# Retiled first-trip logit steps, a rearranged SBUF overlay of the count buffers and first-layer ring, earlier logit prefetch, and feature negation moved to ScalarE

A Trainium2 kernel in raw Bass, reviewed for correctness before it was run.

## The reference

~~~python
import numpy as np
import jax
import jax.numpy as jnp
def _softmax(x, axis=-1):
    return jax.nn.softmax(x, axis=axis)
def _gelu(x):
    return jax.nn.gelu(x, approximate=True)
def _silu(x):
    return jax.nn.silu(x)
def _sigmoid(x):
    return jax.nn.sigmoid(x)
def _layernorm(x, axis=-1, eps=1e-05):
    m = jnp.mean(x, axis=axis, keepdims=True)
    v = jnp.var(x, axis=axis, keepdims=True)
    return (x - m) / jnp.sqrt(v + eps)
def _scatter_add(tgt, idx, src, axis=0):
    return tgt.at[idx].add(src)
def _segment_sum(src, seg, n):
    return jax.ops.segment_sum(src, seg, n)
kernel_name = 'mk_gnn_ffn_d1_gnn_r8_9b7e7c'
def setup_inputs(seed: int=0):
    np.random.seed(seed)
    _w = jnp.asarray
    def _rec_inputs():
        import jax
        import jax.numpy as jnp
        _gk = jax.random.key(seed)
        x = -0.0001126 + 1 * jax.random.normal(jax.random.fold_in(_gk, 1), (1250, 768), jnp.float32)
        _s = jax.random.randint(jax.random.fold_in(_gk, 2), (10000,), 0, 1250, jnp.int32)
        _d = jax.random.randint(jax.random.fold_in(_gk, 3), (10000,), 0, 1250, jnp.int32)
        _loop = jnp.arange(1250, dtype=jnp.int32)
        src = jnp.concatenate([_s, _d, _loop])
        dst = jnp.concatenate([_d, _s, _loop])
        _o = jnp.argsort(dst, stable=True)
        src = src[_o]
        dst = dst[_o]
        return (x, src, dst)
    x, src, dst = _rec_inputs()
    def _L0_gnn_setup():
        import jax, jax.numpy as jnp
        import numpy as np
        N_NODES = 1250
        NEG_SLOPE = 0.2
        EPS = 1e-16
        def gat_layer(x, W, att_src, att_dst, bias, src, dst, heads, out_ch, concat):
            n = x.shape[0]
            h = (x @ W.T).reshape(n, heads, out_ch)
            a_src = jnp.einsum('nhc,hc->nh', h, att_src)
            a_dst = jnp.einsum('nhc,hc->nh', h, att_dst)
            e = a_src[src] + a_dst[dst]
            e = jax.nn.leaky_relu(e, NEG_SLOPE)
            m = jax.ops.segment_max(e, dst, num_segments=n)
            ex = jnp.exp(e - m[dst])
            denom = jax.ops.segment_sum(ex, dst, num_segments=n)
            alpha = ex / (denom[dst] + EPS)
            msg = alpha[:, :, None] * h[src]
            out = jax.ops.segment_sum(msg, dst, num_segments=n)
            if concat:
                out = out.reshape(n, heads * out_ch)
            else:
                out = out.mean(axis=1)
            return out + bias
        key = jax.random.key(seed)
        ks = jax.random.split(key, 12)
        x = jax.random.normal(ks[0], (N_NODES, 768), dtype=jnp.float32)
        edge_index = jax.random.randint(ks[1], (2, 20000), 0, N_NODES, dtype=jnp.int64)
        s1 = 1.0 / np.sqrt(768.0)
        W1 = jax.random.normal(ks[2], (8 * 128, 768), dtype=jnp.float32) * s1
        att_src1 = jax.random.normal(ks[3], (8, 128), dtype=jnp.float32) * (1.0 / np.sqrt(128.0))
        att_dst1 = jax.random.normal(ks[4], (8, 128), dtype=jnp.float32) * (1.0 / np.sqrt(128.0))
        b1 = jnp.zeros((8 * 128,), dtype=jnp.float32)
        s2 = 1.0 / np.sqrt(1024.0)
        W2 = jax.random.normal(ks[5], (1 * 768, 1024), dtype=jnp.float32) * s2
        att_src2 = jax.random.normal(ks[6], (1, 768), dtype=jnp.float32) * (1.0 / np.sqrt(768.0))
        att_dst2 = jax.random.normal(ks[7], (1, 768), dtype=jnp.float32) * (1.0 / np.sqrt(768.0))
        b2 = jnp.zeros((768,), dtype=jnp.float32)
        return {'x': x, 'edge_index': edge_index, 'W1': W1, 'att_src1': att_src1, 'att_dst1': att_dst1, 'b1': b1, 'W2': W2, 'att_src2': att_src2, 'att_dst2': att_dst2, 'b2': b2}
    _L0_gnn_all = _L0_gnn_setup()
    _L0_gnn_in = {k: v for k, v in _L0_gnn_all.items() if k in ('W1', 'att_src1', 'att_dst1', 'b1', 'W2', 'att_src2', 'att_dst2', 'b2')}
    del _L0_gnn_all
    def _L0_ffn_setup():
        import jax, jax.numpy as jnp
        import numpy as np
        ATOM = {'vm': 0, 'im': 1, 'cm': 2, 'sc': 3, 'cc': 4}
        TASK_PAIRS = [('vm', 'sc'), ('vm', 'cc'), ('im', 'sc'), ('im', 'cc'), ('cm', 'sc'), ('cm', 'cc')]
        SRC_IDX = np.array([[ATOM[l], ATOM[r]] for l, r in TASK_PAIRS], dtype=np.int32)
        DST_IDX = np.array([[ATOM[r], ATOM[l]] for l, r in TASK_PAIRS], dtype=np.int32)
        NCLS = 6
        NATOMS = 5
        def _l2norm(x, eps=1e-12):
            return x / jnp.clip(jnp.linalg.norm(x, axis=-1, keepdims=True), eps)
        key = jax.random.key(seed)
        ks = jax.random.split(key, 12)
        B, NPATCH, D, H = (64, 197, 768, 384)
        std = 0.02
        x = jax.random.normal(ks[0], (B, NCLS + NPATCH, D), dtype=jnp.float32)
        fc1_w = jax.random.normal(ks[1], (H, D), dtype=jnp.float32) * std
        fc1_b = jnp.zeros((H,), jnp.float32)
        fc2_w = jax.random.normal(ks[2], (D, H), dtype=jnp.float32) * std
        fc2_b = jnp.zeros((D,), jnp.float32)
        gate_pair = jax.random.normal(ks[3], (NCLS, 2, D), dtype=jnp.float32) * std
        atom_in_w = jax.random.normal(ks[4], (NATOMS, H, D), dtype=jnp.float32) * std
        atom_in_b = jax.random.normal(ks[5], (NATOMS, H), dtype=jnp.float32) * std
        atom_out_w = jax.random.normal(ks[6], (NATOMS, D, H), dtype=jnp.float32) * std
        atom_out_b = jax.random.normal(ks[7], (NATOMS, D), dtype=jnp.float32) * std
        balance_bias = jnp.zeros((NCLS, 2), jnp.float32)
        return {'x': x, 'fc1_w': fc1_w, 'fc1_b': fc1_b, 'fc2_w': fc2_w, 'fc2_b': fc2_b, 'gate_pair': gate_pair, 'atom_in_w': atom_in_w, 'atom_in_b': atom_in_b, 'atom_out_w': atom_out_w, 'atom_out_b': atom_out_b, 'balance_bias': balance_bias}
    _L0_ffn_all = _L0_ffn_setup()
    _L0_ffn_in = {k: v for k, v in _L0_ffn_all.items() if k in ('fc1_w', 'fc1_b', 'fc2_w', 'fc2_b', 'gate_pair', 'atom_in_w', 'atom_in_b', 'atom_out_w', 'atom_out_b', 'balance_bias')}
    del _L0_ffn_all
    return {'x': x, 'src': src, 'dst': dst, 'L0_gnn_W1': _L0_gnn_in['W1'], 'L0_gnn_att_src1': _L0_gnn_in['att_src1'], 'L0_gnn_att_dst1': _L0_gnn_in['att_dst1'], 'L0_gnn_b1': _L0_gnn_in['b1'], 'L0_gnn_W2': _L0_gnn_in['W2'], 'L0_gnn_att_src2': _L0_gnn_in['att_src2'], 'L0_gnn_att_dst2': _L0_gnn_in['att_dst2'], 'L0_gnn_b2': _L0_gnn_in['b2'], 'L0_ffn_fc1_w': _L0_ffn_in['fc1_w'], 'L0_ffn_fc1_b': _L0_ffn_in['fc1_b'], 'L0_ffn_fc2_w': _L0_ffn_in['fc2_w'], 'L0_ffn_fc2_b': _L0_ffn_in['fc2_b'], 'L0_ffn_gate_pair': _L0_ffn_in['gate_pair'], 'L0_ffn_atom_in_w': _L0_ffn_in['atom_in_w'], 'L0_ffn_atom_in_b': _L0_ffn_in['atom_in_b'], 'L0_ffn_atom_out_w': _L0_ffn_in['atom_out_w'], 'L0_ffn_atom_out_b': _L0_ffn_in['atom_out_b'], 'L0_ffn_balance_bias': _L0_ffn_in['balance_bias']}
def reference(x, src, dst, L0_gnn_W1, L0_gnn_att_src1, L0_gnn_att_dst1, L0_gnn_b1, L0_gnn_W2, L0_gnn_att_src2, L0_gnn_att_dst2, L0_gnn_b2, L0_ffn_fc1_w, L0_ffn_fc1_b, L0_ffn_fc2_w, L0_ffn_fc2_b, L0_ffn_gate_pair, L0_ffn_atom_in_w, L0_ffn_atom_in_b, L0_ffn_atom_out_w, L0_ffn_atom_out_b, L0_ffn_balance_bias):
    import jax
    import jax.numpy as jnp
    def _L0_gnn_ref(x, edge_index, W1, att_src1, att_dst1, b1, W2, att_src2, att_dst2, b2):
        import jax, jax.numpy as jnp
        import numpy as np
        N_NODES = 1250
        NEG_SLOPE = 0.2
        EPS = 1e-16
        def gat_layer(x, W, att_src, att_dst, bias, src, dst, heads, out_ch, concat):
            n = x.shape[0]
            h = (x @ W.T).reshape(n, heads, out_ch)
            a_src = jnp.einsum('nhc,hc->nh', h, att_src)
            a_dst = jnp.einsum('nhc,hc->nh', h, att_dst)
            e = a_src[src] + a_dst[dst]
            e = jax.nn.leaky_relu(e, NEG_SLOPE)
            m = jax.ops.segment_max(e, dst, num_segments=n)
            ex = jnp.exp(e - m[dst])
            denom = jax.ops.segment_sum(ex, dst, num_segments=n)
            alpha = ex / (denom[dst] + EPS)
            msg = alpha[:, :, None] * h[src]
            out = jax.ops.segment_sum(msg, dst, num_segments=n)
            if concat:
                out = out.reshape(n, heads * out_ch)
            else:
                out = out.mean(axis=1)
            return out + bias
        src, dst = (edge_index[0], edge_index[1])
        h = gat_layer(x, W1, att_src1, att_dst1, b1, src, dst, heads=8, out_ch=128, concat=True)
        h = jax.nn.relu(h)
        out = gat_layer(h, W2, att_src2, att_dst2, b2, src, dst, heads=1, out_ch=768, concat=True)
        return out
    def _L0_ffn_ref(x, fc1_w, fc1_b, fc2_w, fc2_b, gate_pair, atom_in_w, atom_in_b, atom_out_w, atom_out_b, balance_bias):
        import jax, jax.numpy as jnp
        import numpy as np
        ATOM = {'vm': 0, 'im': 1, 'cm': 2, 'sc': 3, 'cc': 4}
        TASK_PAIRS = [('vm', 'sc'), ('vm', 'cc'), ('im', 'sc'), ('im', 'cc'), ('cm', 'sc'), ('cm', 'cc')]
        SRC_IDX = np.array([[ATOM[l], ATOM[r]] for l, r in TASK_PAIRS], dtype=np.int32)
        DST_IDX = np.array([[ATOM[r], ATOM[l]] for l, r in TASK_PAIRS], dtype=np.int32)
        NCLS = 6
        NATOMS = 5
        def _l2norm(x, eps=1e-12):
            return x / jnp.clip(jnp.linalg.norm(x, axis=-1, keepdims=True), eps)
        src = jnp.asarray(SRC_IDX)
        dst = jnp.asarray(DST_IDX)
        D = x.shape[-1]
        H = atom_in_w.shape[1]
        cls_tokens = x[:, :NCLS]
        patch_tokens = x[:, NCLS:]
        patch_out = jax.nn.gelu(patch_tokens @ fc1_w.T + fc1_b, approximate=False) @ fc2_w.T + fc2_b
        gate_in = _l2norm(cls_tokens.astype(jnp.float32))
        gate_w = _l2norm(gate_pair.astype(jnp.float32))
        gate_logits = jnp.einsum('bnd,nrd->bnr', gate_in, gate_w) + balance_bias[None]
        route_probs = jax.nn.softmax(gate_logits, axis=-1)
        chosen_route = jnp.argmax(route_probs, axis=-1)
        hid_all = jax.nn.gelu(jnp.einsum('bnd,ahd->bnah', cls_tokens, atom_in_w) + atom_in_b[None, None], approximate=False)
        sh_pair = hid_all[:, jnp.arange(NCLS)[:, None], src, :]
        route_out_w = atom_out_w[dst.reshape(-1)].reshape(NCLS, 2, D, H)
        route_candidates = jnp.einsum('bnrh,nrdh->bnrd', sh_pair, route_out_w) + atom_out_b[dst][None]
        chosen_w = jnp.take_along_axis(route_probs, chosen_route[..., None], axis=-1)
        chosen_cand = jnp.take_along_axis(route_candidates, chosen_route[:, :, None, None], axis=2)[:, :, 0]
        cls_out = chosen_cand * chosen_w.astype(chosen_cand.dtype)
        return jnp.concatenate([cls_out, patch_out], axis=1)
    edge_index = jnp.stack([src, dst])
    x = x + _L0_gnn_ref(_layernorm(x, axis=-1), edge_index, L0_gnn_W1, L0_gnn_att_src1, L0_gnn_att_dst1, L0_gnn_b1, L0_gnn_W2, L0_gnn_att_src2, L0_gnn_att_dst2, L0_gnn_b2)
    x = x + _L0_ffn_ref(_layernorm(x, axis=-1)[None], L0_ffn_fc1_w, L0_ffn_fc1_b, L0_ffn_fc2_w, L0_ffn_fc2_b, L0_ffn_gate_pair, L0_ffn_atom_in_w, L0_ffn_atom_in_b, L0_ffn_atom_out_w, L0_ffn_atom_out_b, L0_ffn_balance_bias)[0]
    return x
_drawn_inputs = setup_inputs
def setup_inputs(seed=0):
    import zlib
    import numpy as np
    out = dict(_drawn_inputs(seed))
    spreads = {'L0_gnn_b1': (0.0, 0.1),
     'L0_gnn_b2': (0.0, 0.1),
     'L0_ffn_fc1_b': (0.0, 0.334),
     'L0_ffn_fc2_b': (0.0, 0.1),
     'L0_ffn_balance_bias': (0.0, 0.8)}
    factors = {'L0_gnn_att_dst1': 5.077,
     'L0_gnn_att_src2': 7.814,
     'L0_gnn_att_dst2': 64.0,
     'L0_ffn_gate_pair': 64.0,
     'L0_ffn_atom_in_w': 8.0,
     'L0_ffn_atom_in_b': 30.805,
     'L0_ffn_atom_out_w': 8.0,
     'L0_ffn_atom_out_b': 64.0}
    for name, (base, spread) in spreads.items():
        noise = np.random.default_rng([zlib.crc32(name.encode()), seed]).standard_normal(out[name].shape)
        drawn = base * np.exp(spread * noise) if base else spread * noise
        out[name] = jnp.asarray(drawn.astype(out[name].dtype))
    for name, factor in factors.items():
        out[name] = (out[name] * factor).astype(out[name].dtype)
    return out
~~~

## The kernel before

This version passed the check below.

Parts that the change does not touch are left out, as marked.

~~~python
from contextlib import ExitStack
import concourse.bass as bass
from concourse import mybir
F32 = mybir.dt.float32
F32R = mybir.dt.float32r
F16 = mybir.dt.float16
I32 = mybir.dt.int32
ACT = mybir.ActivationFunctionType
ALU = mybir.AluOpType
RMAX = bass.bass_isa.ReduceOp.max
N, D = 1250, 768
H, C = 8, 128
HC = H * C
FH = 384
NE = 21250
NP = 125
NT = N // NP
NG = NT // 2
GW = 2 * NP
CE = 125
NCH = NE // CE
NS = NCH // 2
SUB = 5
NW = NT * SUB
WD = N // NW
TRIP = 3
VISIT = 2 * TRIP - 1
NTRIP = (NCH + VISIT - 1) // VISIT
COLS = 2 * NCH + 4
CLOSE = 16
KD, KC, KF = D // 128, HC // 128, FH // 128
HALF = D // 2
NCLS, NATOM = 6, 5
TOK = 32
QW = D // 4
UNIT0, PIECE = 256, 128
UNITS = [range(0, 8), range(8, NATOM * KF)]
SLOPE = 0.2
EPS = 1e-16
LN_EPS = 1e-5
NORM_EPS = 1e-12
FLOOR = -1e29
LATE = 6
BATCHES = 3 * H // 2
TURNED_BANKS = NG * NG * H
PIECES = [0, 834, 1667, 2500]
RING = 5
PART = 0
FIRST = 8 * NP
FUSED = NT - 2
CENTRED = range(0, FUSED)
ROWT = FUSED - 1
ROWN = ROWT * NP
WH = HC + 2 * H
THIRDS = ((6, 0, 352), (7, 352, 704), (5, 704, WH))
HALVES = ((6, 0, 512), (7, 512, HC))
LAST_HALVES = ((4, 0, 512), (7, 512, HC))
LOGIT0 = HC - 704
TURNED = 256
CUT = 112
ROWS = ((0, CUT), (CUT, NP))
TWO = 16 * len(ROWS)
TBANK = [0, 1, 6, 7, 5]
FIRST_TBANK = [0, 1, 2, 3, 5]
SECOND_TBANK = [6, 0, 1, 5, 3]
T5BANK = [[0, 1, 4, 5, 6]] + [[0, 1, 3, 0, 1]] * (NG - 1)
YBANK = [0, 1, 6]
LAST_YBANK = [(1, 3), (4, 5)]
LAST_UP = [(2, 2, 2), (1, 0, 6)]
COLUMN0 = 256
ATOM_SRC = [(0, 3), (0, 4), (1, 3), (1, 4), (2, 3), (2, 4)]
def ds(start, size):
    return bass.ds(start, size)
def alone(engine):
    engine.nop(nofuse=True)
def freed(engine, semaphore, value):
    if not (isinstance(value, int) and value <= 0):
        engine.wait_ge(semaphore, value)
def at(hh, k, lag):
    kk = k - lag
    return (kk // NG) % 2, kk % NG, 2 * NG * hh + kk, 2 * hh + kk // NG
def batch(hh, k, first):
    if k == NG:
        return 3 * hh, 2 * hh, 0, 0, NT
    if k == NG + LATE // 2:
        return 3 * hh + 1, 2 * hh + 1, 1, 0, LATE
    if k == 0 and not first:
        return 3 * hh + -1, 2 * hh + -1, 1, LATE, NT
    if k == 2 * NG:
        return 3 * hh + 2, 2 * hh + 1, 1, LATE, NT
    return None
def blocks(k, first):
    if first and k < 3:
        return [(2 * k, 2 * k + 1)]
    if first and k == 3:
        return [(6,), (7, 8)]
    if k == 0:
        return [(0,), (1, 2)]
    if k == 2 * NG - 1:
        return [(2 * k + 1,)]
    return [(2 * k + 1, 2 * k + 2)]
def turned_bank(first, step, b):
    return ((FIRST_TBANK, SECOND_TBANK)[step] if first and step < 2 else TBANK)[b]
def last_in(k, b):
    now = turned_bank(True, k, b)
    for b0 in range(5):
        if turned_bank(True, k - 1, b0) == now:
            return b0 + 1
    return None
def down_bank(i, j):
    return 6 if i < NG - 1 else (2, 4)[j]
def gnn_ffn_kernel(nc, x, src_cols, dst_cols, dst_rows, W1, W1T, as1T, ad1T, b1c, W2, W2T, as2T, ad2T,
                   b2, fc1T, fc1b, fc2T, fc2b, gate_pair, atom_inT, atom_inb, atom_outT, atom_outb,
                   balance, out):
    h1_d = nc.dram_tensor("h1_scratch", (N, HC), F32).ap()
    row_d = nc.dram_tensor("src_logit_rows", (H, 2, N), F32).ap()
    lc_d = nc.dram_tensor("log_count_scratch", (N, N), F32).ap()
    rden_d = nc.dram_tensor("reciprocal_scratch", (H, N), F32).ap()
    ctx = ExitStack()
    with ctx:
        def sb(name, shape, dt=F32, where=ctx):
            return where.enter_context(nc.sbuf_tensor(name, shape, dt))
        def sem(name):
            return ctx.enter_context(nc.semaphore(name))
# ... lines 125 to 167 left out
        lo_ctx.close()
        atom_w.append(sb("atom_w2", [128, KD * FH], F32, two_ctx))
        whole = ExitStack()
        gT = sb("gT", [128, KF, GW], F32, whole)
# ... lines 172 to 195 left out
        vm = sb("vm", [2 * NW, 1], F32, early)
        sixteens = sb("sixteens", [1, SUB], F32, early)
        nf = sb("nf", [1, NT, SUB], F32, early)
        st = sb("st", [1, NT], F32, early)
        off = [sb(f"off{i}", [1, NT, SUB], F32, early) for i in range(2)]
        sw = sb("sw", [1, NT, SUB], F32, early)
        need = [sb(f"need{i}", [1, NT, SUB], F32, early) for i in range(4)]
        offw = sb("offw", [1, NT, SUB], F32, early)
        trip = sb("trip", [1, NT], F32, early)
        trip2 = sb("trip2", [1, NT], F32, early)
        run = [sb(f"run{i}", [1, 20], F32, early) for i in range(5)]
        packed = sb("packed", [1, 2 * NT], F32, early)
        early.close()
        LC = sb("LC", [NP, NT, N])
        p1 = ExitStack()
        iota2 = sb("iota2", [CE, SUB * NP, 2], F16, p1)
        gcol = sb("gcol", [CE, COLS], F32, p1)
        r16 = sb("r16", [CE, COLS], F16, p1)
        g16 = [sb(f"g16_{p}", [CE, COLS], F16, p1) for p in range(2)]
        hotk = [sb(f"hotk{w}", [CE, TRIP, NP, 2], F16, p1) for w in range(SUB)]
        hotr = [sb(f"hotr{w}", [CE, TRIP, GW, 2], F16, p1) for w in range(SUB)]
        LCw = [sb(f"LCw{p}", [NP, SUB * GW], F32, p1) for p in range(2)]
        stats = [sb(f"stats{p}", [NP, 2, 6], F32, p1) for p in range(2)]
        mv = [sb(f"mv{p}", [NP, 2], F32, p1) for p in range(2)]
        var = [sb(f"var{p}", [NP, 1], F32, p1) for p in range(2)]
        rstd = sb("rstd", [NP, NT], F32, p1)
        nmr = [sb(f"nmr{p}", [NP, 1], F32, p1) for p in range(2)]
        xin = [sb(f"xin{p}", [NP, D], F32, p1) for p in range(2)]
        xn = [sb("xn0", [NP, D], F32, p1), None]
        w1_hi = sb("w1_hi", [128, KD, WH], F32R, p1)
        whole = ExitStack()
        w1_sb = sb("w1_sb", [128, KD, WH], F32, whole)
        whole.close()
        w1_lo = sb("w1_lo", [128, KD, WH], F32R, p1)
        xn[1] = sb("xn1", [NP, D], F32, p1)
        xT_hi = [sb(f"xT_hi{p}", [128, KD, NP], F32R, p1) for p in range(2)]
        whole = ExitStack()
        xT = [sb(f"xT{p}", [128, KD, NP], F32, whole) for p in range(2)]
        whole.close()
        xT_lo = [sb(f"xT_lo{p}", [128, KD, NP], F32R, p1) for p in range(2)]
        xT_first = sb("xT_first", [128, KD, NP], F32, p1)
        h1st = [sb(f"h1st{p}", [NP, HC], F32, p1) for p in range(2)]
        rows1 = sb("rows1", [H, 2, N], F32, p1)
        early_exp = sb("early_exp", [NP, 1], F32, p1)
        tile_rows = [sb(f"tile_rows{p}", [2 * H, NP], F32, p1) for p in range(2)]
        cols = [sb(f"cols{p}", [NP, 2 * H], F32, p1) for p in range(2)]
        p1.close()
        p3 = ExitStack()
        asb = [sb("asb0", [128, 2, N], F32, p3), None]
        L = [sb(f"L{r}", [NP, N], F32, p3) for r in range(RING)]
        pad_ring = sb("pad_ring", [128, 1240], F32, p3)
        pad_nadh = sb("pad_nadh", [NP, 2 * 16], F32, p3)
        pad_mx = sb("pad_mx", [NP, 2 * 16], F32, p3)
        nm = [sb(f"nm{q}", [NP, NT], F32, p3) for q in range(2)]
        den = [sb(f"den{q}", [NP, NT], F32, p3) for q in range(2)]
        dn = [sb(f"dn{q}", [NP, NT], F32, p3) for q in range(2)]
        rden = [sb(f"rden{q}", [NP, NT], F32, p3) for q in range(2)]
        h1s = [sb(f"h1s{q}", [NP, NT, C], F32, p3) for q in range(2)]
        rrow = sb("rrow", [NT, NP + 3], F32, p3)
        once = ExitStack()
        rdA = [sb(f"rdA{p}", [C, H, NP], F32, once) for p in range(2)]
        once.close()
        asb[1] = sb("asb1", [128, 2, N], F32, p3)
        h1p_hi = [sb(f"h1p_hi{q}", [NP, 2, C], F32R, p3) for q in range(2)]
        h1p_lo = [sb(f"h1p_lo{q}", [NP, 2, C], F32R, p3) for q in range(2)]
        h1p_neg = [sb(f"h1p_neg{q}", [NP, C], F32R, p3) for q in range(2)]
        PT_hi = [sb(f"PT_hi{p}", [NP, 2, GW], F32R, p3) for p in range(2)]
        PT_lo = [sb(f"PT_lo{p}", [NP, GW], F32R, p3) for p in range(2)]
        PT_neg = [sb(f"PT_neg{p}", [NP, GW], F32R, p3) for p in range(2)]
        pad3 = sb("pad3", [128, 140], F32, p3)
        PT = [sb(f"PT{s}", [NP, NT, GW], F32, p3) for s in range(2)]
        once = ExitStack()
        sb("pad_hT", [C, (H - 1) * N], F32, once)
        wrow2 = sb("wrow2", [2, HC], F32, once)
        once.close()
        hT = sb("hT", [C, H, N], F32, p3)
        p3.close()
        p4 = ExitStack()
        w2_ctx = ExitStack()
        w2_hi = sb("w2_hi", [128, KC, D + 2], F32R, w2_ctx)
        w2_ctx.close()
        x2 = [sb(f"x2_{j}", [NP, D], F32, p4) for j in range(2)]
        fc1_sb = sb("fc1_sb", [128, KD, FH], F32, p4)
        whole = ExitStack()
        fc2_sb = sb("fc2_sb", [128, KF, D], F32, whole)
        whole.close()
        fc2_lo = sb("fc2_lo", [128, KF, D], F32R, p4)
        pad5 = sb("pad5", [128, 16], F32, p4)
# ... lines 284 to 322 left out
        bank = [ctx.enter_context(nc.psum_tensor(f"bank{b}", [128, 512], F32)) for b in range(8)]
# ... lines 324 to 385 left out
        def _(sp):
            def load_x(t):
                for a, b in ROWS:
                    sp.dma_start(xin[t % 2][a:b, :], x[t * NP + a:t * NP + b, :]).then_inc(x_in[t % 2], 16)
            def store_lc(t):
                sp.wait_ge(lc_done, t + 1)
                flat = lc_d.rearrange("n m -> (n m)")[t * NP * N:(t + 1) * NP * N]
                for a, b in ROWS:
                    sp.dma_start(flat.rearrange("(w p r) -> p w r", w=SUB, p=NP)[a:b, :, :],
                                 LCw[t % 2][a:b, :].rearrange("p (w r) -> p w r", w=SUB)).then_inc(lc_stored[t % 2], 16)
            def load_lc(t):
                sp.wait_ge(lc_stored[t % 2], TWO * (t // 2 + 1))
                for a, b in ROWS:
                    sp.dma_start(LC[a:b, t, :], lc_d[t * NP + a:t * NP + b, :]).then_inc(lc_in[t // 2], 16)
# ... lines 400 to 427 left out
            def load_features(q, h):
                for a, b in ROWS:
                    sp.dma_start(h1s[q][a:b, :, :], h1_d[:, ds(h * C, C)].rearrange("(s p) c -> p s c", p=NP)[a:b, :, :]
                                 ).then_inc(head_in[q], 16)
            def load_logits(q, h, b):
                c0, c1 = PIECES[b:b + 2]
                row = row_d[ds(h, 1), :, :].rearrange("a b n -> a (b n)")[:, c0:c1]
# ... lines 435 to 442 left out
            for p in range(2):
                sp.wait_ge(h1_stored[p], TWO * (NG - 1))
            sp.wait_ge(xn_ready, NT)
            for a, b in ROWS:
                sp.dma_start(h1s[0][a:b, 0:8, :], h1_d[0:FIRST, 0:C].rearrange("(s p) c -> p s c", p=NP)[a:b, :, :]
                             ).then_inc(head_first, 16)
            sp.wait_ge(h1_stored[0], TWO * NG)
            for a, b in ROWS:
                sp.dma_start(h1s[0][a:b, 8, :], h1_d[FIRST:FIRST + NP, 0:C][a:b, :]).then_inc(head_first, 16)
            store_lc(9)
            load_lc(8)
            for p in range(2):
                sp.wait_ge(h1_stored[p], TWO * NG)
            load_lc(9)
            sp.wait_ge(rows_stored, 32)
            sp.wait_ge(xt_full, NT)
            for b in range(len(PIECES) - 1):
                load_logits(1, 1, b)
            load_features(1, 1)
            sp.wait_ge(wattp, 3)
            sp.dma_start(w2_sb[:, :, 0:D], W2T.rearrange("(k p) n -> p k n", p=128)).then_inc(w2_in, 16)
            def store_reciprocals(m, h, t0, t1):
                sp.wait_ge(rden_rows, m + 1)
                sp.dma_start(rden_d[ds(h, 1), t0 * NP:t1 * NP].rearrange("a (t n) -> (a t) n", t=t1 - t0),
                             rrow[0:t1 - t0, 0:NP]).then_inc(rden_stored, 16)
            def store_even(hh):
                store_reciprocals(3 * hh, 2 * hh, 0, NT)
            def store_odd_first(hh):
                store_reciprocals(3 * hh + 1, 2 * hh + 1, 0, LATE)
            def store_odd_last(hh):
                store_reciprocals(3 * hh + 2, 2 * hh + 1, LATE, NT)
            with sp.Fori(0, H // 2 - 1) as hh:
                for q in range(2):
                    if q == 1:
                        store_odd_first(hh)
                    sp.wait_ge(stt_done, NT * (2 * hh + q) + NT)
                    load_logits(q, 2 * hh + q + 2, 0)
                    (store_even, store_odd_last)[q](hh)
                    for b in range(1, 3):
                        sp.wait_ge(stt_done, NT * (2 * hh + q) + (NT + 2 * b))
                        load_logits(q, 2 * hh + q + 2, b)
                    sp.wait_ge(agg_done, NG * (2 * hh + q) + NG)
                    load_features(q, 2 * hh + q + 2)
            def load_reciprocals(t):
                if t >= 4:
                    sp.wait_ge(scaled, t - 1)
                if t < 2:
                    sp.wait_ge(stt_done, NT * H)
                to = (rdA if t < 2 else rdT)[t % 2]
                sp.dma_start(to[:, :, :], rden_d.rearrange("(a h) n -> a h n", a=1)[:, :, t * NP:(t + 1) * NP]
                             .to_broadcast([C, H, NP])).then_inc(rd_first if t < 2 else rd_in[t % 2], 16)
            store_even(H // 2 - 1)
            store_odd_first(H // 2 - 1)
            sp.wait_ge(rden_stored, 16 * (3 * H // 2 - 1))
            for t in range(2):
                load_reciprocals(t)
            store_odd_last(H // 2 - 1)
            sp.wait_ge(max_done, NT * H)
            sp.wait_ge(rden_stored, 16 * (3 * H // 2))
# ... lines 502 to 504 left out
            for p in range(2):
                sp.wait_ge(lc_stored[p], TWO * NG)
            def lc_load(n):
                if n > 0:
# ... lines 509 to 573 left out
            sp.dma_start(out[N - NP:N - NP + CUT, HALF:D], x2f[1][0:CUT, HALF:D]).then_inc(out_stored[1], 16)
            sp.wait_ge(out_stored[0], TWO * NG)
            sp.wait_ge(out_stored[1], TWO * (NG + 1))
            sp.wait_ge(cls_stored, 16)
        @block.gpsimd
        def _(pool):
# ... lines 580 to 593 left out
            for j in range(2):
                pool.iota(iota2[:, :, j], pattern=[[1, SUB * NP]], base=0, channel_multiplier=0,
                          allow_small_or_imprecise_dtypes=True).then_inc(consts_made, 1)
            pool.memset(powers[:, 0:1], -0.5).then_inc(powers_set, 1)
# ... lines 598 to 623 left out
            def add_bias(n):
                pool.wait_ge(x5_in, TWO * (n + 1))
                pool.tensor_tensor(x5[:, :], x5[:, :], b2_sb[0:NP, :], ALU.add).then_inc(xb_done, 1)
            def start_out(n):
                i, j = n // 2, n % 2
                if i > 0:
                    pool.wait_ge(out_stored[j], TWO * i)
                pool.tensor_tensor(x2f[j][:, :], x2[j][:, :], fc2b_sb[0:NP, :], ALU.add).then_inc(x2f_done[j], 1)
            def after_x2(n):
                i, j = n // 2, n % 2
                pool.wait_ge(x2_done[j], i + 1)
                if n + 1 < NT:
                    load_x5(n + 1)
                pool.wait_ge(ln_step, 3 * n + 3)
                pool.tensor_tensor(rstd5[j][:, :], var5[j][:, :], powers[:, 0:1], ALU.pow).then_inc(rstd5_ready, 1)
                pool.wait_ge(y_ready, n + 1)
                if n > 0:
                    start_out(n - 1)
                if n + 1 < NT:
                    add_bias(n + 1)
            def lower_by_sum(hh, kk):
                n, p = 2 * NG * hh + kk, kk % 2
                pool.wait_ge(tb_evac, NG * n + (PART // 2 + 1))
                alone(pool)
                pool.dma_start(PT_neg[p][:, :].bitcast(F32), PT[p][:, PART + 1, :]).then_inc(raw_moved, 16)
                pool.wait_ge(raw_moved, 16 * n + (16 - 16 * NG))
                alone(pool)
                pool.dma_start(PT_neg[p][:, :].bitcast(F32), PT_hi[p][:, 1, :].bitcast(F32), accum_op=ALU.add
                               ).then_inc(lower_moved[p], 16)
                if kk % NG == 0:
                    q = kk // NG % 2
                    pool.wait_ge(features_high, 2 * hh + kk // NG)
                    alone(pool)
                    pool.tensor_tensor(h1p_lo[q][:, :, :], h1s[q][:, PART:PART + 2, :], h1p_hi[q][:, :, :].bitcast(F32),
                                       ALU.subtract)
                    pool.tensor_scalar(h1p_neg[q][:, :], h1p_hi[q][:, 1, :].bitcast(F32), -1.0, None, ALU.mult
                                       ).then_inc(features_lower, 1)
            for kk in range(NG, 2 * NG):
                lower_by_sum(0, kk)
            with pool.Fori(1, H // 2) as hh:
                for kk in range(2 * NG):
                    lower_by_sum(hh, kk)
            pool.wait_ge(agg_done, NG * H)
            pool.wait_ge(agg_out, NG * H)
            pool.memset(pick[:, :, :, :], 0.0).then_inc(pick_zero, 1)
            load_x5(0)
            pool.wait_ge(bias_in, 16 * 4)
            add_bias(0)
            after_x2(0)
            after_x2(1)
            pool.wait_ge(gate_step, 5)
            pool.tensor_tensor(sr[:, :], sq[:, :], powers[0:NCLS, 1:4], ALU.pow).then_inc(gate_root, 1)
            for n in range(2, NT):
                after_x2(n)
            start_out(NT - 1)
        @block.scalar
        def _(act):
            for a, b in ROWS:
                act.dma_start(srci[a:b, :], src_cols[a:b, :]).then_inc(edges_in, 16)
            act.wait_ge(consts_made, 4)
            act.activation(rstd[:, NT - 1:NT], tiny[:, :], ACT.Ln, bias=tiny[:, 0:1], scale=2.0)
            act.wait_ge(edges_in, 3 * TWO)
            for k in range(0, KD, 2):
                act.dma_start(w1_sb[:, k:k + 2, 0:HC], W1T.rearrange("(k p) n -> p k n", p=128)[:, k:k + 2, :]
                              ).then_inc(w1_in[k // 2], 16)
            act.dma_start(w1n_sb[:, :, :], W1.rearrange("(h c) d -> c h d", c=C)).then_inc(w1n_in, 16)
            def normalise(t):
                p = t % 2
                act.wait_ge(nmr_ready, t - FUSED + 1)
                freed(act, xt_full, t - 1)
                act.activation(xn[p][:, :], xin[p][:, :], ACT.Identity, bias=nmr[p][:, 0:1],
                               scale=rstd[:, t:t + 1]).then_inc(xn_ready, 1)
            def first_turned():
                act.wait_ge(xt_full, 1)
# ... lines 698 to 710 left out
            def log_counts(t):
                act.wait_ge(cnt_full, t + 1)
                freed(act, lc_stored[t % 2], TWO * (t // 2))
                for b in range(3):
                    c0, c1 = b * 2 * GW, min((b + 1) * 2 * GW, SUB * GW)
# ... lines 716 to 718 left out
            def features_out(t):
# ... lines 720 to 726 left out
                if t == NT - 1:
                    act.activation(h1s[0][:, t, :], bank[pieces[0][0]][0:NP, 0:C], ACT.Copy, scale=1.0
                                   ).then_inc(head_in[0], TWO)
                for b, c0, c1 in pieces:
                    c1 = min(c1, HC)
# ... lines 732 to 739 left out
            def centre_first():
                act.wait_ge(stat_step, 3)
                act.activation(xn[0][:, :], xin[0][:, :], ACT.Identity, bias=nmr[0][:, 0:1], scale=1.0).then_inc(xn_ready, 1)
            def means(t):
                p = t % 2
                act.wait_ge(x_in[p], TWO * (t // 2 + 1))
                act.wait_ge(stat_step, 4)
                freed(act, xt_full, t - 1)
                act.activation(xn[p][:, :], xin[p][:, :], ACT.Identity, bias=0.0, scale=1.0,
                               accum_out=mv[p][:, 0:1]).then_inc(mean_step, 1)
                act.wait_ge(mean_step, 2 * t - 1)
                act.activation(stats[p][:, 0, 0:1], mv[p][:, 0:1], ACT.Copy, scale=-1.0 / D).then_inc(mean_step, 1)
                act.wait_ge(mean_step, 2 * t)
            def centre(t):
# ... lines 754 to 757 left out
                freed(act, rstd_ready, 2 * t - 4)
                act.activation(xin[p][:, :], xn[p][:, :], ACT.Square, accum_out=mv[p][:, 1:2]).then_inc(sq_ready, 1)
            def squares(t):
                p = t % 2
# ... lines 762 to 768 left out
            def load_x(t):
                act.wait_ge(sq_ready, t - 2)
                for a, b in ROWS:
                    act.dma_start(xin[t % 2][a:b, :], x[t * NP + a:t * NP + b, :]).then_inc(x_in[t % 2], 16)
            centre_first()
            first_turned()
# ... lines 775 to 790 left out
            for i in range(2, NT):
# ... lines 792 to 798 left out
                if i + 2 in CENTRED:
                    means(i + 2)
                    centre(i + 2)
                    if i + 4 < NT:
                        load_x(i + 4)
                elif i + 2 < NT:
                    normalise(i + 2)
                store_h1(i - 1)
# ... lines 807 to 813 left out
            def exp(hh, k, j, first=False, last=False):
# ... lines 815 to 818 left out
                act.wait_ge(max_done, 2 * n + (j + 1))
                e = act.activation(L[r][:, :], L[r][:, :], ACT.Exp, bias=nm[q][:, t:t + 1], scale=-1.0,
                                   accum_out=den[q][:, t:t + 1])
                if j == 1:
                    e.then_inc(exp_done, 1)
            def evac(hh, k, first=False, last=False):
                lag = 1
                if (first and k < lag) or (last and k - lag >= 2 * NG):
                    return
                q, g, n, h = at(hh, k, lag)
                for b in range(5):
                    act.wait_ge(tb_full, NG * n + b + 1)
                    if b == 0 and not (first and k - lag < 2):
                        act.wait_ge(agg_done, n + -1)
                    turned = bank[turned_bank(first, k - lag, b)]
                    if b == PART // 2 and not (first and k - lag < NG):
                        act.copy(PT_hi[(k - lag) % 2][:, :, :],
                                 turned[0:NP, 0:2 * GW].rearrange("p (s n) -> p s n", s=2))
                        act.activation(PT[(k - lag) % 2][:, PART + 1, :], turned[0:NP, GW:2 * GW], ACT.Copy, scale=-1.0
                                       ).then_inc(tb_evac, 1)
                    else:
                        act.copy(PT[(k - lag) % 2][:, 2 * b:2 * b + 2, :],
                                 turned[0:NP, 0:2 * GW].rearrange("p (s n) -> p s n", s=2)).then_inc(tb_evac, 1)
            def part_higher(hh, k, first=False, last=False):
                if last or k % NG or (first and k == 0):
                    return
                q, g, n, h = at(hh, k, 0)
                act.wait_ge(head_in[q], TWO * (hh + 1))
                act.copy(h1p_hi[q][:, :, :], h1s[q][:, PART:PART + 2, :]).then_inc(features_high, 1)
            def rows_out_of(hh, k, first=False, last=False):
                b = batch(hh, k, first)
                if b is None:
                    return
                m, h, q, t0, t1 = b
                act.wait_ge(rden_turned, m + 1)
                freed(act, rden_stored, 16 * m)
                act.copy(rrow[0:t1 - t0, 0:NP], bank[4][0:t1 - t0, 0:NP]).then_inc(rden_rows, 1)
            def sums_out(hh, k, first=False, last=False):
                lag = 3
                if (first and k < lag) or (last and k - lag >= 2 * NG):
                    return
                q, g, n, h = at(hh, k, lag)
                if first and k == lag:
                    for p in range(2):
                        act.wait_ge(h1_stored[p], TWO * NG)
                    act.wait_ge(rows_stored, 32)
                act.wait_ge(agg_done, n + 1)
# ... lines 866 to 890 left out
            act.wait_ge(tb_full, NG * NG * H)
            act.wait_ge(stt_done, NT * H)
            def w2_higher(ks):
                for k in ks:
                    act.copy(w2_hi[:, k, :], w2_sb[:, k, :]).then_inc(hi_done, 1)
            def finish(p, i):
                act.wait_ge(scaled, 2 * i + (p + 1))
                for h in range(H):
                    part = hT[:, h:h + 1, ds((2 * i + p) * NP, NP)].rearrange("c h n -> c (h n)")
                    r = act.activation(part, part, ACT.Relu, bias=b1_sb[:, h:h + 1], scale=1.0)
                r.then_inc(relu_done, 1)
            def tile_of_hT(p, i):
# ... lines 903 to 920 left out
            for p in range(2):
                act.wait_ge(lc_stored[p], TWO * NG)
            act.wait_ge(agg_out, NG * H)
            act.wait_ge(agg_done, NG * H)
# ... lines 925 to 1045 left out
        def _(pe):
# ... lines 1047 to 1257 left out
            def aggregate(hh, k, first=False, last=False):
# ... lines 1259 to 1264 left out
                if first and k == lag:
                    pe.wait_ge(head_first, 2 * TWO)
                elif g == 0:
                    pe.wait_ge(head_in[q], TWO * (hh + 1))
                if not (first and k - lag < 2):
                    pe.wait_ge(agg_out, n + -1)
                sums = bank[2 + p][:, 0:GW]
                plain = first and k - lag < NG
                for s in range(NT):
                    if first and k == lag and s == 8:
                        pe.wait_ge(head_in[q], TWO * (hh + 1))
                    if plain or s not in (PART, PART + 1):
                        mm = pe.matmul(sums, h1s[q][:, s, :], PT[p][:, s, :], start=(s == (0 if plain else PART + 2)), stop=(plain and s == NT - 1))
                if not plain:
                    if g == 0:
                        pe.wait_ge(features_lower, h)
                    pe.wait_ge(lower_done, n + (1 - NG))
                    for s in range(2):
# ... lines 1283 to 1400 left out
            TERMS = {"hh": (PT5_hi, h2_hi), "hl": (PT5_hi, h2_lo), "lh": (PT5_lo, h2_hi)}
# ... lines 1402 to 1589 left out
        def _(dve):
            def first_statistics():
                dve.wait_ge(x_in[0], TWO)
                for b in range(2):
                    s = dve.bn_stats(stats[0][:, b, :], xin[0][:, b * HALF:(b + 1) * HALF])
# ... lines 1595 to 1601 left out
            dve.memset(attz[:, :, :], 0.0).then_inc(attz_set, 1)
            dve.wait_ge(edges_in, 3 * TWO)
            chunks = dsr[:, :].rearrange("s (j e) -> s j e", j=2)
            dve.tensor_reduce(cmin[:, :], chunks, mybir.AxisListType.X, ALU.min).then_inc(span_step, 1)
# ... lines 1606 to 1673 left out
            def local_rows(t):
                dve.tensor_scalar(g16[t % 2][:, :], gcol[:, :], -float(t * SUB * NP), None, ALU.add).then_inc(g16_set, 1)
            def plan_of(t):
                aways = dve.value_load(plan[0:1, t:t + 1], min_val=0, max_val=(1 << 4 * SUB) - 1)
# ... lines 1678 to 1774 left out
            for k in range(KD):
# ... lines 1776 to 1780 left out
                dve.tensor_tensor(w1_lo[:, k, 0:HC], w1_sb[:, k, 0:HC], w1_hi[:, k, 0:HC].bitcast(F32),
                                  ALU.subtract).then_inc(w1_lo_done, 1)
            dve.wait_ge(wattp, 1)
            for c in range(4):
# ... lines 1785 to 1841 left out
                m, h, q, t0, t1 = b
                dve.wait_ge(exp_done, NG * h + t1 // 2)
                dve.tensor_scalar(dn[q][:, t0:t1], den[q][:, t0:t1], EPS, None, ALU.add).then_inc(dn_done, 1)
                dve.wait_ge(dn_done, m + 1)
                dve.reciprocal(rden[q][:, t0:t1], dn[q][:, t0:t1]).then_inc(rden_ready, 1)
            def logits(hh, k, first=False, last=False):
                if last:
                    return
                for tiles in blocks(k, first):
                    for s in tiles:
                        q, t, h, n = s // NT % 2, s % NT, 2 * hh + s // NT, 2 * NT * hh + s
                        if t == 0:
                            if first and s == 0:
                                dve.wait_ge(asb_first, 16)
                            else:
                                dve.wait_ge(asb_in[q], 16 * (len(PIECES) - 1) * (hh + q))
                        if not (first and s < RING):
                            dve.wait_ge(tb_full, NG * (2 * NG * hh + ((s - RING) // 2 + 1)))
                        elif s in (3, 4):
                            dve.wait_ge(lc_stored[s - 3], TWO * NG)
                        dve.scalar_tensor_tensor(L[s % RING][:, :], asb[q][0:NP, 1, :],
                                                 nad1[:, ds(h, 1), t:t + 1].rearrange("p h t -> p (h t)"),
                                                 asb[q][0:NP, 0, :], ALU.add, ALU.max).then_inc(stt_done, 1)
                    if tiles[-1] == blocks(k, first)[-1][-1]:
                        reciprocals(hh, k, first=first)
                    for s in tiles:
                        q, t, n = s // NT % 2, s % NT, 2 * NT * hh + s
                        dve.wait_ge(stt_done, n + 1)
                        if first and s < NT and s % 2 == 0:
                            dve.wait_ge(lc_in[s // 2], 2 * TWO)
                        alone(dve)
                        dve.tensor_tensor_reduce(out=L[s % RING][:, :], in0=L[s % RING][:, :], in1=LC[:, t, :], scale=-1.0,
                                                 scalar=-FLOOR, op0=ALU.add, op1=ALU.min,
                                                 accum_out=nm[q][:, t:t + 1]).then_inc(max_done, 1)
            def lower_part(hh, k, first=False, last=False):
                lag = 1
                if (first and k - lag < NG) or (last and k - lag >= 2 * NG):
                    return
                q, g, n, h = at(hh, k, lag)
                p = (k - lag) % 2
                dve.wait_ge(tb_evac, NG * n + (PART // 2 + 1))
                if not (first and k - lag < NG + 2):
                    dve.wait_ge(agg_done, n + -1)
                dve.tensor_tensor(PT_lo[p][:, :], bank[turned_bank(first, k - lag, PART // 2)][0:NP, 0:GW],
                                  PT_hi[p][:, 0, :].bitcast(F32), ALU.subtract).then_inc(lower_done, 1)
            def step(hh, k, **at_end):
                logits(hh, k, **at_end)
# ... lines 1889 to 1901 left out
            def w2_lower(ks):
                for k in ks:
                    dve.wait_ge(hi_done, k + 1)
                    dve.tensor_tensor(w2_lo[:, k, :], w2_sb[:, k, :], w2_hi[:, k, :].bitcast(F32), ALU.subtract
                                      ).then_inc(lo_done, 1)
            def scale(p, i):
                if isinstance(i, int) and i == 0:
                    dve.wait_ge(rd_first, 16 * 2)
# ... lines 1910 to 1928 left out
            for p in range(2):
                dve.wait_ge(lc_stored[p], TWO * NG)
            def h2_out(p, i):
                t = 2 * i + p
# ... lines 1933 to 1946 left out
            def tile_lower(p, i):
                dve.wait_ge(tile_ready, 2 * i + (p + 1))
                dve.tensor_tensor(h1Tt_lo[p][:, :, :], hT[:, :, ds((2 * i + p) * NP, NP)],
                                  h1Tt_hi[p][:, :, :].bitcast(F32), ALU.subtract).then_inc(tile_lo_done, 1)
            tile_lower(0, 0)
            tile_lower(1, 0)
# ... lines 1953 to 1970 left out
            def lower_5(i):
                for b in range(5):
                    dve.wait_ge(tb_evac, TURNED_BANKS + 5 * i + b + 1)
                    dve.tensor_tensor(PT5_lo[:, 2 * b:2 * b + 2, :],
                                      bank[T5BANK[i][b]][0:NP, 0:2 * GW].rearrange("p (s n) -> p s n", s=2),
                                      PT5_hi[:, 2 * b:2 * b + 2, :].bitcast(F32), ALU.subtract).then_inc(t5_evac, 1)
            def reciprocals_5(i):
                dve.wait_ge(exp_done, NG * H + 2 * i + 2)
# ... lines 1979 to 1981 left out
            def mask_5(n):
                j = n % 2
                dve.wait_ge(slope5, n + 1)
                dve.tensor_tensor(L5[j][:, :], L5[j][:, :], as2[:, :], ALU.max).then_inc(stt_done, 1)
                dve.wait_ge(stt_done, NT * H + n + 1)
                dve.wait_ge(lct_in, TWO * (n + 1))
                alone(dve)
                dve.tensor_tensor_reduce(out=L5[j][:, :], in0=L5[j][:, :], in1=LCt[:, :], scale=1.0,
# ... lines 1990 to 1993 left out
            def norm_5(i, j, first=False):
# ... lines 1995 to 2017 left out
                dve.tensor_scalar(y5[j][:, :], x2[j][:, :], mv5[j][:, 0:1], rstd5[j][:, 0:1],
                                  ALU.subtract, ALU.mult).then_inc(y_ready, 1)
            def lower_gelu(i):
                dve.wait_ge(gelu_done, 2 * i + 1)
# ... lines 2022 to 2025 left out
            def lower_last(j):
                columns = slice(j * NP, (j + 1) * NP)
                for ms in (((0, 1, 2),), ((0,), (1,), (2,)))[j]:
                    dve.wait_ge(gelu_kept, NG + (0, ms[0] + 1)[j])
                    part = slice(ms[0], ms[-1] + 1)
                    dve.tensor_tensor(gT_lo[:, part, columns], gT[:, part, columns], gT_hi[:, part, columns].bitcast(F32),
                                      ALU.subtract).then_inc(gelu_lower, 1)
            def lower_fc2():
                for m in range(KF):
# ... lines 2035 to 2155 left out
def kernel(**inputs):
# ... lines 2157 to 2189 left out
    for name, value in fed.items():
        value = np.ascontiguousarray(value)
        arrays[f"in_{name}"] = value
        args.append(nc.dram_tensor(f"in_{name}", value.shape, mybir.dt.from_np(value.dtype), kind="ExternalInput").ap())
    out = nc.dram_tensor("out_0", (N, D), F32, kind="ExternalOutput").ap()
# ... lines 2195 to 2198 left out
~~~

## The change

The change aims to shorten the start and the steady state of the first attention layer. It separates the two log-count staging buffers, so that the logit ring lies over only one of them and one wait can go. It also regroups the tiles handled per step in the first trip. The last pieces of the next head's logits are fetched with less pacing, the negated feature block is produced on ScalarE beside the rounded one, and Pool prepares the feature remainder before it moves the turned block. Pads keep the later buffers at their old addresses.

~~~diff
--- before.py
+++ after.py
@@ -89,14 +89,12 @@
     if k == 2 * NG:
         return 3 * hh + 2, 2 * hh + 1, 1, LATE, NT
     return None
 def blocks(k, first):
-    if first and k < 3:
+    if first and k < NG:
         return [(2 * k, 2 * k + 1)]
-    if first and k == 3:
-        return [(6,), (7, 8)]
-    if k == 0:
-        return [(0,), (1, 2)]
+    if k == 0 or first and k == NG:
+        return [(2 * k,), (2 * k + 1, 2 * k + 2)]
     if k == 2 * NG - 1:
         return [(2 * k + 1,)]
     return [(2 * k + 1, 2 * k + 2)]
 def turned_bank(first, step, b):
@@ -213,15 +211,17 @@
         r16 = sb("r16", [CE, COLS], F16, p1)
         g16 = [sb(f"g16_{p}", [CE, COLS], F16, p1) for p in range(2)]
         hotk = [sb(f"hotk{w}", [CE, TRIP, NP, 2], F16, p1) for w in range(SUB)]
         hotr = [sb(f"hotr{w}", [CE, TRIP, GW, 2], F16, p1) for w in range(SUB)]
-        LCw = [sb(f"LCw{p}", [NP, SUB * GW], F32, p1) for p in range(2)]
+        LCw = [sb("LCw0", [NP, SUB * GW], F32, p1)]
+        xin = [sb("xin0", [NP, D], F32, p1)]
         stats = [sb(f"stats{p}", [NP, 2, 6], F32, p1) for p in range(2)]
         mv = [sb(f"mv{p}", [NP, 2], F32, p1) for p in range(2)]
         var = [sb(f"var{p}", [NP, 1], F32, p1) for p in range(2)]
         rstd = sb("rstd", [NP, NT], F32, p1)
         nmr = [sb(f"nmr{p}", [NP, 1], F32, p1) for p in range(2)]
-        xin = [sb(f"xin{p}", [NP, D], F32, p1) for p in range(2)]
+        LCw.append(sb("LCw1", [NP, SUB * GW], F32, p1))
+        xin.append(sb("xin1", [NP, D], F32, p1))
         xn = [sb("xn0", [NP, D], F32, p1), None]
         w1_hi = sb("w1_hi", [128, KD, WH], F32R, p1)
         whole = ExitStack()
         w1_sb = sb("w1_sb", [128, KD, WH], F32, whole)
@@ -242,11 +242,12 @@
         p1.close()
         p3 = ExitStack()
         asb = [sb("asb0", [128, 2, N], F32, p3), None]
         L = [sb(f"L{r}", [NP, N], F32, p3) for r in range(RING)]
-        pad_ring = sb("pad_ring", [128, 1240], F32, p3)
+        PT_lo = [sb(f"PT_lo{p}", [NP, GW], F32R, p3) for p in range(2)]
+        pad_ring = sb("pad_ring", [128, 728], F32, p3)
         pad_nadh = sb("pad_nadh", [NP, 2 * 16], F32, p3)
-        pad_mx = sb("pad_mx", [NP, 2 * 16], F32, p3)
+        pad_mx = sb("pad_mx", [NP, 2 * 16 + 304], F32, p3)
         nm = [sb(f"nm{q}", [NP, NT], F32, p3) for q in range(2)]
         den = [sb(f"den{q}", [NP, NT], F32, p3) for q in range(2)]
         dn = [sb(f"dn{q}", [NP, NT], F32, p3) for q in range(2)]
         rden = [sb(f"rden{q}", [NP, NT], F32, p3) for q in range(2)]
@@ -259,11 +260,10 @@
         h1p_hi = [sb(f"h1p_hi{q}", [NP, 2, C], F32R, p3) for q in range(2)]
         h1p_lo = [sb(f"h1p_lo{q}", [NP, 2, C], F32R, p3) for q in range(2)]
         h1p_neg = [sb(f"h1p_neg{q}", [NP, C], F32R, p3) for q in range(2)]
         PT_hi = [sb(f"PT_hi{p}", [NP, 2, GW], F32R, p3) for p in range(2)]
-        PT_lo = [sb(f"PT_lo{p}", [NP, GW], F32R, p3) for p in range(2)]
         PT_neg = [sb(f"PT_neg{p}", [NP, GW], F32R, p3) for p in range(2)]
-        pad3 = sb("pad3", [128, 140], F32, p3)
+        pad3 = sb("pad3", [128, 348], F32, p3)
         PT = [sb(f"PT{s}", [NP, NT, GW], F32, p3) for s in range(2)]
         once = ExitStack()
         sb("pad_hT", [C, (H - 1) * N], F32, once)
         wrow2 = sb("wrow2", [2, HC], F32, once)
@@ -476,12 +476,12 @@
                     if q == 1:
                         store_odd_first(hh)
                     sp.wait_ge(stt_done, NT * (2 * hh + q) + NT)
                     load_logits(q, 2 * hh + q + 2, 0)
+                    sp.wait_ge(stt_done, NT * (2 * hh + q) + (NT + 2))
+                    load_logits(q, 2 * hh + q + 2, 1)
                     (store_even, store_odd_last)[q](hh)
-                    for b in range(1, 3):
-                        sp.wait_ge(stt_done, NT * (2 * hh + q) + (NT + 2 * b))
-                        load_logits(q, 2 * hh + q + 2, b)
+                    load_logits(q, 2 * hh + q + 2, 2)
                     sp.wait_ge(agg_done, NG * (2 * hh + q) + NG)
                     load_features(q, 2 * hh + q + 2)
             def load_reciprocals(t):
                 if t >= 4:
@@ -642,23 +642,21 @@
                 if n + 1 < NT:
                     add_bias(n + 1)
             def lower_by_sum(hh, kk):
                 n, p = 2 * NG * hh + kk, kk % 2
+                if kk % NG == 0:
+                    q = kk // NG % 2
+                    pool.wait_ge(features_high, 2 * hh + kk // NG)
+                    alone(pool)
+                    pool.tensor_tensor(h1p_lo[q][:, :, :], h1s[q][:, PART:PART + 2, :], h1p_hi[q][:, :, :].bitcast(F32),
+                                       ALU.subtract).then_inc(features_lower, 1)
                 pool.wait_ge(tb_evac, NG * n + (PART // 2 + 1))
                 alone(pool)
                 pool.dma_start(PT_neg[p][:, :].bitcast(F32), PT[p][:, PART + 1, :]).then_inc(raw_moved, 16)
                 pool.wait_ge(raw_moved, 16 * n + (16 - 16 * NG))
                 alone(pool)
                 pool.dma_start(PT_neg[p][:, :].bitcast(F32), PT_hi[p][:, 1, :].bitcast(F32), accum_op=ALU.add
                                ).then_inc(lower_moved[p], 16)
-                if kk % NG == 0:
-                    q = kk // NG % 2
-                    pool.wait_ge(features_high, 2 * hh + kk // NG)
-                    alone(pool)
-                    pool.tensor_tensor(h1p_lo[q][:, :, :], h1s[q][:, PART:PART + 2, :], h1p_hi[q][:, :, :].bitcast(F32),
-                                       ALU.subtract)
-                    pool.tensor_scalar(h1p_neg[q][:, :], h1p_hi[q][:, 1, :].bitcast(F32), -1.0, None, ALU.mult
-                                       ).then_inc(features_lower, 1)
             for kk in range(NG, 2 * NG):
                 lower_by_sum(0, kk)
             with pool.Fori(1, H // 2) as hh:
                 for kk in range(2 * NG):
@@ -843,8 +841,9 @@
                 if last or k % NG or (first and k == 0):
                     return
                 q, g, n, h = at(hh, k, 0)
                 act.wait_ge(head_in[q], TWO * (hh + 1))
+                act.activation(h1p_neg[q][:, :], h1s[q][:, PART + 1, :], ACT.Copy, scale=-1.0)
                 act.copy(h1p_hi[q][:, :, :], h1s[q][:, PART:PART + 2, :]).then_inc(features_high, 1)
             def rows_out_of(hh, k, first=False, last=False):
                 b = batch(hh, k, first)
                 if b is None:
@@ -1856,10 +1855,10 @@
                             else:
                                 dve.wait_ge(asb_in[q], 16 * (len(PIECES) - 1) * (hh + q))
                         if not (first and s < RING):
                             dve.wait_ge(tb_full, NG * (2 * NG * hh + ((s - RING) // 2 + 1)))
-                        elif s in (3, 4):
-                            dve.wait_ge(lc_stored[s - 3], TWO * NG)
+                        elif s == 3:
+                            dve.wait_ge(lc_stored[0], TWO * NG)
                         dve.scalar_tensor_tensor(L[s % RING][:, :], asb[q][0:NP, 1, :],
                                                  nad1[:, ds(h, 1), t:t + 1].rearrange("p h t -> p (h t)"),
                                                  asb[q][0:NP, 0, :], ALU.add, ALU.max).then_inc(stt_done, 1)
                     if tiles[-1] == blocks(k, first)[-1][-1]:
~~~

## The check

The check is the build for the chip, then a run in the instruction-level simulator with its race detector on. The run must end, and the outputs must be finite and agree with the reference within bounds. The ways it can end:

A. it passes
B. a data race: two accesses to the same memory (SBUF, PSUM or DRAM) that nothing orders, a PSUM bank conflict among them
C. a semaphore race: a wait that different increments can meet, or an increment or clear that is not ordered with a wait and can change what the wait sees
D. deadlock or hang: instructions wait on each other for ever, whether the build finds the cycle, the simulator stops, or the run times out
E. NaN or inf turns up in an output or on the way
F. wrong values: finite, but they differ from the reference by more than the check allows
G. a read of memory that was never written or still holds another tile's data, or an access out of bounds
H. the build refuses the kernel: no space, an operand or instruction that the hardware rules do not allow, or a check of the builder such as low-precision accumulation
I. the chip stops the program with an error

## The review, before the run

**SBUF overlay (highest risk).** `p1` and `p3` start at the same address. Sizes below are float32 columns from that base. Rows are rounded to 32 bytes; the pads agree with this, since 1240 − 728 = 512 = two `PT_lo` of 256.

- p1 after: `iota2` to `hotr` end at 7144. Then `LCw0` 7144–8400, `xin0` 8400–9168, small statistics to 9264, `LCw1` 9264–10520 (data to 10514), `xin1` 10520–11288, `xn0` 11288–12056.
- p3 after: `asb0` to 2504, `L0`–`L4` 2504–8784, `PT_lo` 8784–9296, pads to 10392. Then `nm` 10392–10424, `den` to 10456, `dn` to 10488, `rden` to 10520, and `h1s[0]` from 10520.

`L4` (7528–8784) no longer meets `LCw1`, so dropping `lc_stored[1]` is right for the ring. The extra 304 columns in `pad_mx` put `h1s[0]` exactly at `xin1`. However, `nm`, `den`, `dn` and `rden` now fill the last 128 columns of `LCw1`. Before, they were at 10088–10216, inside the old `xin0`.

`store_lc(9)` reads all 1250 columns of `LCw[1]` by DMA. SP issues it late, after the `h1s[0]` slot 8 load. DVE writes `nm[0][:, 0:1]` at tile 0 with `accum_out=nm[q][:, t:t + 1]`. The waits visible before that are `asb_first`, `stt_done` and `lc_in[0]`.

`lc_in[0]` covers only `load_lc(0)` and `load_lc(1)`. Those need the first store on each parity, not `lc_stored[1] >= TWO * NG`. At tile 3 DVE waits only for `lc_stored[0]`. The first wait that implies the last store is `lc_in[4]` at tile 8, through `load_lc(9)`. So `nm` columns 0–7, and the `den` columns ScalarE writes after `max_done`, are unordered against that DMA. The Trainium skill page "DMA: Bandwidth & Descriptors" says only the full completion count shows that a DMA is done. `asb_first` would close this only if its hidden issuer waits for the last store. The old waits at tiles 3 and 4 suggest it does not.

**`h1s[0]` slots 6 and 7** now lie on `xn0` (11288–11544). SP waits for `h1_stored` of tiles 0–7 and `xn_ready` 10. This is safe if PE turns tile 8 before tile 7's features leave. ACT's pattern (`normalise(i + 2)`, `store_h1(i - 1)`) suggests so, but the PE lines are hidden.

**`PT_lo`** now meets `xin0`, the small statistics and 26 columns of `LCw1`. Its first write comes after step 5, past the `lc_in[4]` wait: safe at the start. Phase-4 buffers over 8784–9296 now need order against PE's last reads; their layout is hidden.

**Later addresses.** The shift +304 − 512 + 208 = 0 puts `PT` and `hT` back in place.

**`blocks`.** The first trip covers 0–9 in pairs, then 10, (11,12), (13,14), (15,16), (17,18), 19, each once. Ring waits need groups already exponentiated; tile 12 needs group 3. `reciprocals` at k=5 needs tile 9, done at k=4. No cycle found.

**SP order.** `stt_done` at `NT` already frees all of `asb[q]`, so removing the later pacing is safe. `store_odd_last` needs only the next trip's step 0, whose `asb[0]` loads are already issued.

**Feature parts.** ACT writes `h1p_neg` before `h1p_hi`, whose increment Pool waits for; PE waits for `features_lower`, still one increment per head. Reuse is held by `head_in`, after `agg_done`. Negation with rounding gives the same values as before.

**Least trust:** `nm`/`den` placed inside `LCw1` together with the removed `lc_stored[1]` wait.

A 19%, B 67%, C 2%, D 3%, E 1%, F 5%, G 1%, H 1%, I 1%.
Forecast: B

## The result

The version failed with a data race.

~~~text
RaceCondition: Single-core race (core 0)
READ(LCw1) without proper synchronization with prior op WRITE(nm0) which is DVE instruction #234, but this READ is only synchronized with DVE instructions through #225. The current op is SDMA packets on HWDGE queue of SP (qSPDynamicHW) engines 0,1,2,3,4,5,6,7,8,9,10,11,12,13,14,15 (#63 on engine 0).
Prior Instruction I-9514 : DVE TENSOR_TENSOR_REDUCE_ADD_MIN out=[dt.float32@L0_set:[[1250, 125], [1, 1250]], dt.float32@nm0_set:[[10, 125], [1, 1]]] in=[dt.float32@L0_set:[[1250, 125], [1, 1250]], dt.float32@LC_set:[[12500, 125], [1, 1250]], 100000000000000000000000000000, -1] isa_opcode=174 verify=True op_name=TENSOR_TENSOR_REDUCE_ADD_MIN rd1_en=True subdim=0 shape=CustomDveShape.TTSS imm2=0.0 row=1 perf_max=0 stateful=False 
Current Instruction I-144 :  SP DMACopy wait:S[lc_done]>=10 out=[dt.float32@log_count_scratch_set+1406250:[[250, 112], [31250, 5], [1, 250]]] in=[dt.float32@LCw1_set:[[1250, 112], [250, 5], [1, 250]]] queue=qSPDynamicHW mode=Copy oob_is_err=True cce_op=AluOpType.bypass single_packet=False ant_dge_precooked=True  update:S[lc_stored1]+=16
~~~

## The repair

A later version passed the same check. Against the failing version:

~~~diff
--- before.py
+++ after.py
@@ -240,35 +240,35 @@
         tile_rows = [sb(f"tile_rows{p}", [2 * H, NP], F32, p1) for p in range(2)]
         cols = [sb(f"cols{p}", [NP, 2 * H], F32, p1) for p in range(2)]
         p1.close()
         p3 = ExitStack()
         asb = [sb("asb0", [128, 2, N], F32, p3), None]
         L = [sb(f"L{r}", [NP, N], F32, p3) for r in range(RING)]
         PT_lo = [sb(f"PT_lo{p}", [NP, GW], F32R, p3) for p in range(2)]
         pad_ring = sb("pad_ring", [128, 728], F32, p3)
         pad_nadh = sb("pad_nadh", [NP, 2 * 16], F32, p3)
-        pad_mx = sb("pad_mx", [NP, 2 * 16 + 304], F32, p3)
+        pad_mx = sb("pad_mx", [NP, 2 * 16 + 432], F32, p3)
         nm = [sb(f"nm{q}", [NP, NT], F32, p3) for q in range(2)]
         den = [sb(f"den{q}", [NP, NT], F32, p3) for q in range(2)]
         dn = [sb(f"dn{q}", [NP, NT], F32, p3) for q in range(2)]
         rden = [sb(f"rden{q}", [NP, NT], F32, p3) for q in range(2)]
         h1s = [sb(f"h1s{q}", [NP, NT, C], F32, p3) for q in range(2)]
         rrow = sb("rrow", [NT, NP + 3], F32, p3)
         once = ExitStack()
         rdA = [sb(f"rdA{p}", [C, H, NP], F32, once) for p in range(2)]
         once.close()
         asb[1] = sb("asb1", [128, 2, N], F32, p3)
         h1p_hi = [sb(f"h1p_hi{q}", [NP, 2, C], F32R, p3) for q in range(2)]
         h1p_lo = [sb(f"h1p_lo{q}", [NP, 2, C], F32R, p3) for q in range(2)]
         h1p_neg = [sb(f"h1p_neg{q}", [NP, C], F32R, p3) for q in range(2)]
         PT_hi = [sb(f"PT_hi{p}", [NP, 2, GW], F32R, p3) for p in range(2)]
         PT_neg = [sb(f"PT_neg{p}", [NP, GW], F32R, p3) for p in range(2)]
-        pad3 = sb("pad3", [128, 348], F32, p3)
+        pad3 = sb("pad3", [128, 220], F32, p3)
         PT = [sb(f"PT{s}", [NP, NT, GW], F32, p3) for s in range(2)]
         once = ExitStack()
         sb("pad_hT", [C, (H - 1) * N], F32, once)
         wrow2 = sb("wrow2", [2, HC], F32, once)
         once.close()
         hT = sb("hT", [C, H, N], F32, p3)
         p3.close()
         p4 = ExitStack()
         w2_ctx = ExitStack()
~~~

## Which parts matter

Each of these was run through the same check:

- only the part of the repair at lines 249 to 249 (from `pad_mx = sb("pad_mx", [NP, 2 * 16 + 304], F32, p3)`) of the failing version: was refused by the build ("AssertionError: ran out of SBUF while allocating tensor hT (dt.float32[128, 8, 1250]); need 40000B, have 39696B (base=189648, top=229344) /   line 2194, in kernel: gnn_ffn_kernel(nc, *args, out) /   line 271, in gnn_ffn_kernel: hT = sb("hT", [C, H, N], F32, p3)")
- only the part of the repair at lines 265 to 265 (from `pad3 = sb("pad3", [128, 348], F32, p3)`) of the failing version: failed with a data race, as before

## Why

**The fault.** `p1` and `p3` start at the same SBUF address, and the change moves buffers in both. Sizes here are float32 columns from that base, with rows rounded to 32 bytes.

- In `p1`, the small statistics end at 9264. `LCw.append(sb("LCw1", ...))` then takes 9264–10520, with data up to 10514.
- In `p3`, `asb0` ends at 2504, `L0`–`L4` at 8784, `PT_lo` at 9296, `pad_ring` (728) at 10024 and `pad_nadh` at 10056.
- `pad_mx` with `2 * 16 + 304` ends at 10392. So `nm` starts at 10392, and `nm`, `den`, `dn` and `rden` fill 10392–10520.

The first column of `nm0` is therefore column 1128 of `LCw1`. In the older version `nm` stood at 10088, inside the old `xin0`, and did not touch either `LCw`.

**The two accesses.** The reader in the message waits for `lc_done` >= 10 and writes at offset 1406250 = 9 × 125 × 1250. It is the first row piece of `store_lc(9)`. SP reaches it only after `sp.wait_ge(h1_stored[0], TWO * NG)` and the load of slot 8 of `h1s[0]`.

The writer uses `L0`, column 0 of `nm0` and row 0 of `LC`, so it is tile s = 0. It belongs to the first trip: a later tile 0 comes after the first trip's tile 8, whose wait on `lc_in[4]` already implies this store.

Before that write DVE waits on `asb_first`, `stt_done` and `lc_in[0]`. `lc_in[0]` needs only `load_lc(0)` and `load_lc(1)`, hence only the first store of each parity. In the other direction, the DMA is ordered only after DVE instructions through #225, while the write is #234. In the run the write came first, and the later read of `LCw1` found it.

By the visible waits, `nm0` columns 0–7, and the `den` columns ScalarE writes for those tiles, stand equally open. Tile 8 is the first to wait for `lc_in[4]`, which needs `load_lc(9)` and so the last store. The checker stopped at the first conflict, so those others were not reported.

**What did not cause it.** The removed wait on `lc_stored[1]` stood at tile 4. Tile 0's reduction comes before it, so putting that wait back would not order this write (not run). It would order the reductions from tile 4 on, and so `nm0` columns 4–7, but not columns 0–3.

**The repair.** `pad_mx` at `2 * 16 + 432` ends at 10520. `nm` to `rden` now occupy 10520–10648, past the end of `LCw1` and over the start of `xin1`. The shared bytes are gone, so this cures the fault. The printed lines do not show what orders the last reads of `xin1` before `nm`, but the passing run covers it.

The cut of `pad3` from 348 to 220 removes no race, because it moves only what is allocated after `pad3`. It gives back the 128 columns. With the `pad_mx` line alone the build had 39696 B for `hT` and needed 40000 B. With the `pad3` line alone the race stayed. Both lines are needed: the first for the fault, the second for space and to keep `PT` and `hT` at their addresses.

The new `blocks`, the logit prefetch, the Pool order and the ScalarE negation all remain in the repaired version, which passes.

A wait for `lc_stored[1]` at `TWO * NG` before tile 0's reduction would also order the accesses, at the cost of time (not run). The evidence does not settle whether the hidden issuer of `asb_first` gives any further order. The message shows only that it does not give enough.

## On a chip

Yes: if DVE's write lands before the DMA has read that column, `store_lc(9)` stores a row statistic as a log count of tile 9, `load_lc(9)` brings it back into `LC`, and the logits that use it are wrong without an error. This rests on the code and on the Trainium skill's "Trainium Architecture — The Big Picture", which says that engines run independently and that unsynchronised access to the same memory is a real hazard. How often the chip would run in that order is not shown.

## The review in hindsight

The review was right, and the deciding step was laying both overlays out in columns: "`nm`, `den`, `dn` and `rden` now fill the last 128 columns of `LCw1`". It then went through the visible waits before tile 0, found that `lc_in[0]` reaches only the first stores, left `asb_first` open because its issuer is hidden, and named `store_lc(9)` against `nm[0]`. The tool reported exactly that pair.

One point is loose in the closing line, "`nm`/`den` placed inside `LCw1` together with the removed `lc_stored[1]` wait". The removed wait stood at tile 4, after tile 0's reduction in DVE order, so it could not have protected this write; it would have covered only the writes from tile 4 on. The review had already called its removal right for the ring; for the reported pair the placement alone made the race.

## What to carry to other kernels

When buffers of two phases share addresses and either side moves, recompute the overlap of every small buffer, not only of the large ones the move was meant for. For each new overlap, find the last reads and writes of the old buffer on every engine and queue, and follow each wait before each engine's first new write to the exact increment it needs; a wait for an early load or store says nothing about the last one. Pads chosen to hold one address can push their neighbours onto a live buffer, and a pad widened in one place may have to be paid back in another, as the build refusal showed.
